# A change to a kernel

A Trainium2 kernel in raw Bass. Each change is traced through the code before it is run; then its result is given, and at the end why.

## The inputs

The reference program's inputs, by name, type and shape:

~~~text
L0_attn_hidden_states: float32 [16, 256, 128]
L0_attn_Wq: float32 [128, 128]
L0_attn_bq: float32 [128]
L0_attn_Wk: float32 [128, 128]
L0_attn_bk: float32 [128]
L0_attn_Wv: float32 [128, 128]
L0_attn_bv: float32 [128]
L0_attn_W1: float32 [128, 128]
L0_attn_b1: float32 [128]
L0_attn_W2: float32 [128, 16]
L0_attn_b2: float32 [16]
L0_ffn_router_w: float32 [32, 128]
L0_ffn_router_bias: float32 [32]
L0_ffn_gate_w: float32 [32, 128, 128]
L0_ffn_up_w: float32 [32, 128, 128]
L0_ffn_down_w: float32 [32, 128, 128]
L0_ffn_sgate_w: float32 [512, 128]
L0_ffn_sup_w: float32 [512, 128]
L0_ffn_sdown_w: float32 [128, 512]
L1_attn_ln1_g: float32 [128]
L1_attn_ln1_b: float32 [128]
L1_attn_ln2_g: float32 [128]
L1_attn_ln2_b: float32 [128]
L1_attn_time_decay: float32 [128]
L1_attn_time_first: float32 [128]
L1_attn_time_mix_k: float32 [128]
L1_attn_time_mix_v: float32 [128]
L1_attn_time_mix_r: float32 [128]
L1_attn_att_Wk: float32 [128, 128]
L1_attn_att_Wv: float32 [128, 128]
L1_attn_att_Wr: float32 [128, 128]
L1_attn_att_Wo: float32 [128, 128]
L1_attn_cm_k: float32 [128]
L1_attn_cm_r: float32 [128]
L1_attn_ffn_Wk: float32 [512, 128]
L1_attn_ffn_Wr: float32 [128, 128]
L1_attn_ffn_Wv: float32 [128, 512]
L1_ffn_shared_w1: float32 [512, 128]
L1_ffn_shared_w2: float32 [128, 512]
L1_ffn_experts_w1: float32 [8, 512, 128]
L1_ffn_experts_w2: float32 [8, 128, 512]
L1_ffn_gate_w: float32 [8, 128]
~~~

## The kernel

This version passes the check below. Parts that the changes do not touch are left out, as marked.

~~~python
import itertools
from contextlib import ExitStack
import numpy as np
import concourse.bass as bass
from concourse import mybir
F32 = mybir.dt.float32
F32R = mybir.dt.float32r
BF16 = mybir.dt.bfloat16
I32 = mybir.dt.int32
ALU = mybir.AluOpType
ACT = mybir.ActivationFunctionType
AX = mybir.AxisListType
P = 128
NB, T = 16, 256
TILES = NB * T // P
GROUPS = 8
TPG = TILES // GROUPS
GW = TPG * P
BPG = GW // T
TPB = T // P
N = TILES * P
HEADS, HD = 16, 8
HR = 32
LO, HI = 16, 16
VC = 2 * HD + 2
PARTS = 3
HQ = 4
E0, K0, SH0 = 32, 4, 4
E1, K1, CH1 = 8, 2, 4
ROWS0 = -(-(K0 * TILES // 2 + E0 - 1) // TPG) * GW
ROWS1 = -(-(K1 * TILES // 2 + E1 - 1) // TPG) * GW
CH_RWKV = 4
RWKV_IN = ("ln1_g", "ln1_b", "ln2_g", "ln2_b", "time_decay", "time_first", "time_mix_k", "time_mix_v", "time_mix_r",
           "cm_k", "cm_r", "att_Wk", "att_Wv", "att_Wr", "att_Wo", "ffn_Wr")
LN_EPS = 1e-5
STD_EPS = 1e-6
ROOT_SEED = 1597463007.0
ROOT_STEPS = 3
FROM = 1
XPARTS = 4
NEVER = -1e38
OUTSIDE = -3e38
def at(tile, start, size=P):
    return tile[:, bass.ds(start, size)]
def pipelined(eng, n, step):
    assert n % 2 == 0
    step(0, 0)
    with eng.Fori(0, n // 2 - 1) as i2:
        step(i2 * 2 + 1, 1)
        step(i2 * 2 + 2, 0)
    step(n - 1, 1)
    step(n, 0)
def is_at(i, n):
    return isinstance(i, int) and i == n
def groups(eng, group):
    group(0, True)
    with eng.Fori(1, GROUPS) as g:
        group(g, False)
def together(*streams):
    streams = list(streams)
    while streams:
        for x in list(streams):
            if next(x, streams) is streams:
                streams.remove(x)
class Chain:
    def __init__(self, eng, sem, base=0):
        self.eng, self.sem, self.base, self.n = eng, sem, base, 0
    def mark(self, ins):
        self.n += 1
        ins.then_inc(self.sem, 1)
    def wait(self):
        self.eng.wait_ge(self.sem, FROM + self.base + self.n)
    def link(self, ins):
        self.mark(ins)
        self.wait()
def build(nc, a, out):
    top = ExitStack()
# ... lines 78 to 85 stand in the diff
                ready.append(nc.alloc_semaphore(f"ready_{next(serial)}"))
                engines[i % len(engines)].sem_inc(ready[-1], FROM)
            nc.all_engine_barrier()
        def semaphore(name):
# ... lines 90 to 105 stand in the diff
        ident = keep("ident", P)
        ones = keep("ones", P)
        stats = keep("stats", TILES * 6)
        mean = keep("mean", TILES)
        rstd = keep("rstd", TILES)
        spread = keep("spread", TILES)
        root_tmp = keep("root_tmp", 2 * TILES)
        g_stats, g_mv = keep("g_stats", TPG * 6), keep("g_mv", TPG * 2)
        g_rstd, g_var = (keep(n, TPG) for n in ("g_rstd", "g_var"))
        scale_y1, shift_y1, shift_x1 = (keep(n, TILES) for n in ("scale_y1", "shift_y1", "shift_x1"))
        rows_of0, weight0 = keep("rows_of0", TILES * K0, I32), keep("weight0", K0 * TILES)
        ys0 = nc.dram_tensor("e0_ys1", (ROWS0, P), F32, kind="Internal").ap()
        zeros = keep("zeros", P)
        sorted_rows = [[nc.dram_tensor(f"e{layer}_xs{i}", (n, P), F32, kind="Internal").ap() for i in range(2)]
                       for layer, n in enumerate((ROWS0, ROWS1))]
        rows_cleared = [nc.alloc_semaphore(f"e{layer}_rows_cleared") for layer in range(2)]
        def merge_stats(c, st, mean_, var_, tmp_, count):
            s = st.rearrange("p (t s) -> p t s", s=6)
            c.mark(nc.vector.tensor_tensor(mean_, s[:, :, 1], s[:, :, 4], ALU.add))
            c.link(nc.vector.tensor_tensor(tmp_, s[:, :, 1], s[:, :, 4], ALU.subtract))
            c.mark(nc.vector.tensor_scalar(mean_, mean_, 0.5, None, ALU.mult))
            c.link(nc.vector.tensor_tensor(tmp_, tmp_, tmp_, ALU.mult))
            c.mark(nc.vector.tensor_tensor(var_, s[:, :, 2], s[:, :, 5], ALU.add))
            c.link(nc.vector.tensor_scalar(tmp_, tmp_, count / 2, None, ALU.mult))
            c.link(nc.vector.tensor_tensor(var_, var_, tmp_, ALU.add))
        def merge_steps(c, st, mean_, var_, tmp_, count):
            s = st.rearrange("p (t s) -> p t s", s=6)
            c.mark(nc.vector.tensor_tensor(mean_, s[:, :, 1], s[:, :, 4], ALU.add))
            c.mark(nc.vector.tensor_tensor(tmp_, s[:, :, 1], s[:, :, 4], ALU.subtract))
            yield
            c.wait()
            c.mark(nc.vector.tensor_scalar(mean_, mean_, 0.5, None, ALU.mult))
            c.mark(nc.vector.tensor_tensor(tmp_, tmp_, tmp_, ALU.mult))
            c.mark(nc.vector.tensor_tensor(var_, s[:, :, 2], s[:, :, 5], ALU.add))
            yield
            c.wait()
            c.mark(nc.vector.tensor_scalar(tmp_, tmp_, count / 2, None, ALU.mult))
            yield
            c.wait()
            c.mark(nc.vector.tensor_tensor(var_, var_, tmp_, ALU.add))
            yield
            c.wait()
        def inverse_root_steps(c, y, v, tmp):
            c.mark(nc.vector.tensor_scalar(y.bitcast(I32), v.bitcast(I32), -0.5, ROOT_SEED, ALU.mult, ALU.add))
            yield
            for _ in range(ROOT_STEPS):
                c.wait()
                c.mark(nc.vector.tensor_tensor(tmp, y, y, ALU.mult))
                yield
                c.wait()
                c.mark(nc.vector.scalar_tensor_tensor(tmp, tmp, -0.5, v, ALU.mult, ALU.mult))
                yield
                c.wait()
                c.mark(nc.vector.scalar_tensor_tensor(y, tmp, 1.5, y, ALU.add, ALU.mult))
                yield
            c.wait()
        def inverse_root(c, y, v, tmp):
            for _ in inverse_root_steps(c, y, v, tmp):
                pass
        def merged_root(c, st, mean_, rstd_, tmp_):
            merge_stats(c, st, mean_, rstd_, tmp_, P // 2)
            c.link(nc.vector.tensor_scalar(tmp_, rstd_, 1.0 / P, LN_EPS, ALU.mult, ALU.add))
            inverse_root(c, rstd_, tmp_, root_tmp[:, 0:rstd_.shape[1]])
        def group_root_steps(c, st, mv, rstd_, var_, tmp):
            for t in range(TPG):
                c.mark(nc.vector.bn_aggr(mv[:, 2 * t:2 * t + 2], st[:, t * 6:t * 6 + 6]))
            yield
            c.wait()
            c.mark(nc.vector.tensor_scalar(var_[:, :], mv[:, :].rearrange("p (t s) -> p t s", s=2)[:, :, 1], LN_EPS, None,
                                           ALU.add))
            yield
            c.wait()
            yield from inverse_root_steps(c, rstd_[:, :], var_[:, :], tmp)
        def group_stats(c, src, st):
            for t in range(TPG):
                c.mark(nc.vector.bn_stats(st[:, t * 6:t * 6 + 6], src[:, t * P:(t + 1) * P]))
        def group_root(c, src, st, mv, rstd_, var_):
            group_stats(c, src, st)
            c.wait()
            for _ in group_root_steps(c, st, mv, rstd_, var_, root_tmp[:, 0:TPG]):
                pass
        def residual_norm(dve, c, g, y, normed):
            group_root(c, y, g_stats, g_mv, g_rstd, g_var)
            for t in range(TPG):
                cols = slice(t * P, (t + 1) * P)
                last = nc.vector.tensor_scalar(y[:, cols], y[:, cols], g_mv[:, 2 * t:2 * t + 1], g_rstd[:, t:t + 1],
                                               ALU.subtract, ALU.mult)
            last.then_inc(normed, 1)
        def residual_add(pool, g, normed, added):
            pool.wait_ge(normed, FROM + g + 1)
            nc.gpsimd.tensor_tensor(at(x_tok, g * GW, GW), at(x_tok, g * GW, GW),
                                    at(y_tok, g * GW, GW), ALU.add).then_inc(added, 1)
        def transposes(pe, src, banks, ready, done, evacuated, which):
            for g in which:
                pe.wait_ge(ready, FROM + g + 1)
                if g >= 2:
                    pe.wait_ge(evacuated, FROM + g - 1)
                for t in range(TPG):
                    o = (g * TPG + t) * P
                    last = nc.tensor.transpose(banks[g % 2][:, t * P:(t + 1) * P], src[:, o:o + P], ident[:, :])
                last.then_inc(done, 1)
        with ExitStack() as s:
            x_loaded = [semaphore("x_loaded") for _ in range(XPARTS)]
            made = semaphore("constants_made")
            with nc.Block() as block:
                @block.sync
                def _(sp):
                    per = NB // XPARTS
                    for i in range(XPARTS):
                        sp.dma_start(x_tok[:, i * per * T:(i + 1) * per * T].rearrange("p (b u c) -> p b u c", u=TPB, c=P),
                                     a["x"][i * per:(i + 1) * per].rearrange("b (u p) c -> p b u c", p=P)).then_inc(
                                         x_loaded[i], 16)
                @block.vector
                def _(dve):
                    nc.vector.memset(ones[:, :], 1.0)
                    nc.vector.memset(zeros[:, :], 0.0)
                @block.gpsimd
                def _(pool):
                    nc.gpsimd.memset(ident[:, :], 0.0).then_inc(made, 1)
                    pool.wait_ge(made, FROM + 1)
# ... lines 226 to 238 stand in the diff
    ident, ones = env["ident"], env["ones"]
    phase = ExitStack()
    with phase:
        def sb(name, cols, dt=F32, rows=P):
            return phase.enter_context(nc.sbuf_tensor(name, [rows, cols], dt))
        PR = 2 * HR
        proj = {"q": sb("proj_q", N, rows=PR), "k": sb("proj_k", N, rows=PR)}
        pstat = {w: sb(f"pstat_{w}", NB * 6, rows=PR) for w in "qk"}
        pmean = {w: sb(f"pmean_{w}", NB, rows=PR) for w in "qk"}
        pvar = {w: sb(f"pvar_{w}", NB, rows=PR) for w in "qk"}
        ptmp = sb("ptmp", NB, rows=PR)
        v_tok = sb("v_tok", N)
        q_parts = sb("q_parts", N, F32R)
        pick = sb("pick", HEADS * P, F32R)
        pick_made, rows_cleared = env["plain_semaphore"]("pick_made"), env["plain_semaphore"]("rows_cleared")
        with ExitStack() as s:
            def tb(name, cols, dt=F32, rows=P):
                return s.enter_context(nc.sbuf_tensor(name, [rows, cols], dt))
            sem = lambda n: env["semaphore"](n)
            ps = [s.enter_context(nc.psum_tensor(f"ps{i}", [P, GW], F32)) for i in range(8)]
            w = {n: tb(f"w_{n}", P) for n in ("Wv", "W1")}
            w_qk = tb("w_qk", 2 * P)
            b_qk = tb("b_qk", 2 * P)
            w2 = tb("w2", PR)
            b = {n: tb(f"b_{n}", 1) for n in ("bv", "b1")}
            b2 = tb("b2", 1, rows=PR)
            h_fm = tb("h_fm", N)
            qk_tok = tb("qk_tok", LO * 2 * P)
            rows_fm = {"q": h_tok, "k": y_tok}
            v_fm, v_cent = tb("v_fm", GW), tb("v_cent", GW)
            gelu = {x: tb(f"gelu_{x}", GW) for x in "qk"}
            part_weight = tb("part_weight", 1)
            vstat, vmean = tb("vstat", BPG * 6), tb("vmean", BPG)
            weights, cleared = sem("weights"), sem("w2_cleared")
            WLOADS = len(w) + len(b) + 4 + 4
            stats_done, self_done = sem("stats_done"), sem("dve_done")
            rows_ready, fm_ps, fm_sb = sem("rows_ready"), sem("fm_ps"), sem("fm_sb")
            v_ps, v_sb = sem("v_ps"), sem("v_sb")
            qk_ps, qk_sb, turned_ps, turned_sb = map(sem, ("qk_ps", "qk_sb", "turned_ps", "turned_sb"))
            up_ps = {x: sem(f"up_{x}_ps") for x in "qk"}
            up_sb = {x: sem(f"up_{x}_sb") for x in "qk"}
            pr_ps = {x: sem(f"pr_{x}_ps") for x in "qk"}
            pr_sb = {x: sem(f"pr_{x}_sb") for x in "qk"}
            pstats_done = sem("pstats_done")
            v_self, centred, vt_ps, vt_sb = sem("v_self"), sem("centred"), sem("vt_ps"), sem("vt_sb")
            NQ, GPH, HT = LO // 2, GROUPS // 2, TILES // 2
            NTURN = 2 * HEADS // TPG
            up = {"q": ps[3], "k": ps[4]}
            down = {"q": ps[5], "k": ps[6]}
            with nc.Block() as block:
                @block.sync
                def _(sp):
                    for n in w:
                        sp.dma_start(w[n][:, :], a[n]).then_inc(weights, 16)
                    for n in b:
                        sp.dma_start(b[n][:, :], a[n]).then_inc(weights, 16)
                    for i, n in enumerate("qk"):
                        sp.dma_start(w_qk[:, i * P:(i + 1) * P], a["W" + n]).then_inc(weights, 16)
                        sp.dma_start(b_qk[:, i * P:(i + 1) * P],
                                     a["b" + n].rearrange("c o -> o c").partition_broadcast(P)).then_inc(weights, 16)
                    sp.wait_ge(cleared, FROM + 4)
                    for r in range(2):
                        sp.dma_start(w2[:, r * HR:r * HR + HEADS], a["W2"]).then_inc(weights, 16)
                        sp.dma_start(b2[r * HR:r * HR + HEADS, :], a["b2"]).then_inc(weights, 16)
                    for rows, done in zip(env["sorted_rows"], env["rows_cleared"]):
                        for x in rows:
                            sp.dma_start(x.rearrange("(p n) c -> p n c", p=P),
                                         env["zeros"][:, :].unsqueeze(1).broadcast_to([P, x.shape[0] // P, P])).then_inc(
                                             done, 16)
                @block.gpsimd
                def _(pool):
                    nc.gpsimd.memset(w2[:, :], 0.0).then_inc(cleared, 1)
                    nc.gpsimd.memset(b2[:, :], 0.0).then_inc(cleared, 1)
                    pool.wait_ge(cleared, FROM + 2)
                    nc.gpsimd.memset(part_weight[0:P // 2, :], 1.0).then_inc(cleared, 1)
                    nc.gpsimd.memset(part_weight[P // 2:P, :], 0.5).then_inc(cleared, 1)
                @block.tensor
                def _(pe):
                    env["transposes"](pe, h_tok, ps[6:8], rows_ready, fm_ps, fm_sb, range(GPH))
                    pe.wait_ge(weights, FROM + WLOADS * 16)
# ... lines 319 to 369 left out
                def _(act):
# ... lines 371 to 405 left out
                def _(dve):
# ... lines 407 to 441 left out
                    for _ in row_roots(0):
# ... lines 443 to 452 left out
                    for n, _ in enumerate(row_roots(1)):
# ... lines 454 to 462 left out
                    def centre(g):
# ... lines 464 to 478 left out
                        dve.sem_inc(centred, 1)
# ... lines 480 to 497 left out
        with ExitStack() as s:
# ... lines 499 to 533 left out
            with nc.Block() as block:
                @block.vector
                def _(dve):
# ... lines 537 to 616 left out
                def _(act):
                    act.sem_inc(qk_sb, AHEAD)
# ... lines 619 to 663 left out
                def _(pool):
# ... lines 665 to 667 left out
                    pool.sem_inc(parted, AHEAD)
# ... lines 669 to 722 left out
                def _(pe):
                    pe.sem_inc(qk_ps, AHEAD)
# ... lines 725 to 799 left out
def routed(nc, a, env, layer):
    x_tok, y_tok, h_tok, ident = (env[n] for n in ("x_tok", "y_tok", "h_tok", "ident"))
    stats, mean, rstd, spread = (env[n] for n in ("stats", "mean", "rstd", "spread"))
    gated = layer == 0
    E, K, SH, WE = ((E0, K0, SH0, WE0), (E1, K1, CH1, WE1))[layer]
    pre = f"e{layer}_"
# ... lines 806 to 819 left out
    if gated:
        assert ROWS == ROWS0
        ys.append(env["ys0"])
    OVER = NP - 1 if gated else NP
    with ExitStack() as s:
# ... lines 825 to 889 left out
        h_ready, fm_ps, fm_sb, lo_sb, logit_ps, logit_sb = map(
            sem, ("h_ready", "fm_ps", "fm_sb", "lo_sb", "logit_ps", "logit_sb"))
        shifted, exped, mask_ready, counted, summed, ranked, placed, owner_ready, owner_ps = map(
            sem, ("shifted", "exped", "mask_ready", "counted", "summed", "ranked", "placed", "owner_ready", "owner_ps"))
        dve_own, gate_ps, up_ps, silu_ready, hidden_ready, sum_ps, sum_out = map(
            sem, ("dve_own", "gate_ps", "up_ps", "silu_ready", "hidden_ready", "sum_ps", "sum_out"))
        scattered = [plain(f"scattered{i}") for i in range(GROUPS)]
        loaded = [sem(f"loaded{i}") for i in range(XB)]
        stored = [sem(f"stored{i}") for i in range(YB)]
        gathered = [plain(f"gathered{i}") for i in range(GB)]
        x_ps, x_sb, first_ps, t_silu, t_hidden, h_ps, h_sb, y_ps, y_sb = map(
            sem, ("x_ps", "x_sb", "first_ps", "t_silu", "t_hidden", "h_ps", "h_sb", "y_ps", "y_sb"))
        combined, own = sem("combined"), sem("own")
        c_loaded = sem("c_loaded") if gated else None
        normed, x_ready = sem("normed"), sem("x_ready")
        x_stats_done = sem("x_stats_done") if gated else sem("out_stored")
        def tile(x, t):
            return x[:, t * P:(t + 1) * P]
        def group(x, g):
            return x[:, g * GW:(g + 1) * GW]
        with nc.Block() as block:
            @block.sync
            def _(sp):
                sp.dma_start(router[:, :], a["router" if gated else "gate_w1"]).then_inc(small, 16)
                if gated:
                    sp.dma_start(bias[:, :], a["router_bias"].partition_broadcast(P)).then_inc(small, 16)
                for i, (n, c) in enumerate(SPLIT):
                    sp.dma_start(w_stage[i][:, :], a[n]).then_inc(staged, 16)
                sp.dma_start(w_down[:, :], a["sdown0" if gated else "sw2"]).then_inc(big, 16)
                WC = E // 4 * WE
                for i in range(4):
                    sp.dma_start(w_all[:, i * WC:(i + 1) * WC],
                                 a["w0" if gated else "w1"][:, i * WC:(i + 1) * WC]).then_inc(big, 16)
                if gated:
                    for n in RWKV_IN:
                        sp.dma_start(env["c_in"][n][:, :], a[n]).then_inc(c_loaded, 16)
                sp.wait_ge(lo_made, FROM + len(SPLIT))
                for n in range(QUADS + LAG):
                    if n < QUADS:
                        part, q = divmod(n, JQ)
                        if q == 0:
                            for g in range(part * GPP, (part + 1) * GPP):
                                sp.wait_ge(scattered[g], 16 * TPG * K)
                        if n >= XB:
                            sp.wait_ge(x_ps, FROM + n - XB + 1)
                        sp.dma_start(x_rows[n % XB][:, :].rearrange("p (t c) -> p t c", c=P),
                                     xs[part][q * GW:(q + 1) * GW].rearrange("(t p) c -> p t c", p=P)).then_inc(
                                         loaded[n % XB], 16)
                    if n >= LAG:
                        m = n - LAG
                        sp.wait_ge(y_sb, FROM + m + 1)
                        sp.dma_start(ys[m // JQ][m % JQ * GW:(m % JQ + 1) * GW].rearrange("(t p) c -> p t c", p=P),
                                     y_rows[m % YB][:, :].rearrange("p (t c) -> p t c", c=P)).then_inc(stored[m % YB], 16)
                if not gated:
                    for g in range(GROUPS):
                        sp.wait_ge(x_ready, FROM + g + 1)
                        sp.dma_start(env["out"][g * BPG:(g + 1) * BPG].rearrange("b (u p) c -> p b u c", p=P),
                                     group(x_tok, g).rearrange("p (b u c) -> p b u c", u=TPB, c=P)).then_inc(
                                         x_stats_done, 16)
                    sp.wait_ge(x_stats_done, FROM + 16 * GROUPS)
                else:
                    for i in range(YB):
                        sp.wait_ge(stored[i], FROM + 16 * ((QUADS - 1 - i) // YB + 1))
                    sp.wait_ge(c_loaded, FROM + 16 * len(RWKV_IN))
            @block.gpsimd
            def _(pool):
                nc.gpsimd.memset(ones_bf[:, :], 1.0).then_inc(constants, 1)
                nc.gpsimd.memset(later[:, :], -1.0).then_inc(constants, 1)
                nc.gpsimd.memset(one_row[:, :], 1.0).then_inc(constants, 1)
                flow3 = flow[:, :].rearrange("p (e t) -> p e t", t=PT)
                nc.gpsimd.memset(flow3[:, :, 0:1], 0.0).then_inc(constants, 1)
                nc.gpsimd.memset(flow3[:, :, 1:PT], 1.0).then_inc(constants, 1)
                nc.gpsimd.iota(tile_start[:, 0:1], pattern=[[P * P, 1]], base=0, channel_multiplier=P,
                               allow_small_or_imprecise_dtypes=True).then_inc(constants, 1)
                pool.wait_ge(constants, FROM + 6)
                nc.gpsimd.affine_select(out=later[:, :], in_=later[:, :], compare_op=ALU.is_ge, fill=0.0, base=0,
                                        pattern=[[-1, P]], channel_multiplier=1).then_inc(constants, 1)
                for i, (n, c) in enumerate(SPLIT):
                    pool.wait_ge(staged, FROM + 16 * len(SPLIT))
                    nc.gpsimd.tensor_copy(w_hi[n][:, :], w_stage[i][:, :]).then_inc(hi_made, 1)
# ... lines 970 to 975 stand in the diff
                    for t in range(part * PT, (part + 1) * PT):
                        for k in range(K):
                            nc.gpsimd.indirect_dma_start(
                                out=xs[part], out_offset=bass.IndirectOffsetOnAxis(ap=rows_of[:, t * K + k:t * K + k + 1], axis=0),
                                in_=tile(h_tok, t), in_offset=None, bounds_check=ROWS - 1).then_inc(scattered[t // TPG], 16)
                        if (t + 1) * K % 8 == 0:
                            pool.wait_ge(scattered[t // TPG], 16 * K * (t % TPG + 1))
                for part in range(OVER):
                    last = (part + 1) * JQ
                    for i in range(YB):
                        pool.wait_ge(stored[i], FROM + 16 * ((last - 1 - i) // YB + 1))
                    for t in range(part * PT, (part + 1) * PT):
                        if t >= GB:
                            pool.wait_ge(combined, FROM + t - GB + 1)
                        for k in range(K):
                            nc.gpsimd.indirect_dma_start(
                                out=got[t % GB][:, k * P:(k + 1) * P], out_offset=None, in_=ys[part],
                                in_offset=bass.IndirectOffsetOnAxis(ap=rows_of[:, t * K + k:t * K + k + 1], axis=0),
                                bounds_check=ROWS - 1).then_inc(gathered[t % GB], 16)
                        g = t // TPG
                        if t % TPG == TPG - 1 and g % GPP:
                            env["residual_add"](pool, g - 1, normed, x_ready)
                    env["residual_add"](pool, (part + 1) * GPP - 1, normed, x_ready)
            @block.tensor
            def _(pe):
                def turn(g):
                    if g >= NORMED:
                        pe.wait_ge(h_ready, FROM + g + 1 - NORMED)
                    pe.wait_ge(fm_sb, FROM + g)
                    for t in range(TPG):
                        last = nc.tensor.transpose(ps_t[:, t * P:(t + 1) * P], tile(h_tok, g * TPG + t), ident[:, :])
                    last.then_inc(fm_ps, 1)
                def route(g):
                    if g == 0:
                        pe.wait_ge(small, FROM + (32 if gated else 16))
                    pe.wait_ge(fm_sb, FROM + g + 1)
                    i = g % GPP
                    if i == 0 and g:
                        pe.wait_ge(owner_ps, FROM + g // GPP)
                        pe.wait_ge(table_read, FROM + g // GPP)
                    for t in range(TPG):
                        last = nc.tensor.matmul(ps_l[:, (i * TPG + t) * E:(i * TPG + t + 1) * E],
                                                h_fm[g][:, t * P:(t + 1) * P], router[:, :], start=True, stop=True)
                    last.then_inc(logit_ps, 1)
                def totals(part):
                    if part == 0:
                        pe.wait_ge(constants, FROM + 7)
                    pe.wait_ge(mask_ready, FROM + part + 1)
                    nc.tensor.matmul(ps_count[:, 0:PE_COLS], ones_bf[:, :], M.rearrange("p t e -> p e t"),
                                     start=True, stop=True).then_inc(counted, 1)
                def ranks(part):
                    pe.wait_ge(summed, FROM + part + 1)
                    nc.tensor.matmul(ps_count[:, 0:PE_COLS], later[:, :], mask[:, :], start=True, stop=True).then_inc(ranked, 1)
                def owners(part):
                    pe.wait_ge(owner_ready, FROM + part + 1)
                    nc.tensor.matmul(ps_l[0:1, 0:P], owner[:, :], ident[:, :], start=True, stop=True).then_inc(owner_ps, 1)
                def products(dst, name, o, g):
                    wh, wl = w_hi[name][:, o:o + P], w_lo[name][:, o:o + P]
                    nc.tensor.matmul(dst, wl, h_hi[g][:, :], start=True, stop=False)
                    nc.tensor.matmul(dst, wh, h_lo[g][:, :], start=False, stop=False)
                    return nc.tensor.matmul(dst, wh, h_hi[g][:, :], start=False, stop=True)
                def shared_first(n):
                    g, i = divmod(n, SH)
                    if n == 0:
                        pe.wait_ge(lo_made, FROM + len(SPLIT))
                    if i == 0:
                        pe.wait_ge(lo_sb, FROM + g + 1)
                    pe.wait_ge(hidden_ready, FROM + max(n - 1, 0))
                    if gated:
                        products(ps_gu[n % 2][:, 0:GW], "sgate0", i * P, g).then_inc(gate_ps, 1)
                        products(ps_gu[n % 2][:, GW:2 * GW], "sup0", i * P, g).then_inc(up_ps, 1)
                    else:
                        products(ps_up[n % 2][:, :], "sw1", i * P, g).then_inc(up_ps, 1)
                def shared_second(n):
                    g, i = divmod(n, SH)
                    if n == 0:
                        pe.wait_ge(big, FROM + 16 * 5)
                    if i == 0:
                        pe.wait_ge(sum_out, FROM + max(g - len(ps_sum) + 1, 0))
                    pe.wait_ge(hidden_ready, FROM + n + 1)
# ... lines 1056 to 1099 left out
                cols = [[pe.alloc_register(f"{pre}col{i}_{t}") for t in range(TPG)] for i in range(3)]
# ... lines 1101 to 1190 left out
            def _(act):
# ... lines 1192 to 1301 left out
            def _(dve):
# ... lines 1303 to 1340 left out
                def choose(part):
# ... lines 1342 to 1359 left out
                    dve.sem_inc(mask_ready, 1)
# ... lines 1361 to 1368 left out
                def bases(part):
# ... lines 1370 to 1379 left out
                    dve.sem_inc(summed, 1)
                def place(part):
# ... lines 1382 to 1392 left out
                    dve.sem_inc(placed, 1)
                    c.link(nc.vector.tensor_reduce(owner[:, :], below[:, :], axis=AX.X, op=ALU.add))
                    c.link(nc.vector.tensor_scalar(owner[:, :], owner[:, :], float(E - 1), float(WE), ALU.min, ALU.mult))
                    dve.sem_inc(owner_ready, 1)
                def table(part):
                    dve.wait_ge(owner_ps, FROM + part + 1)
                    c.link(nc.vector.tensor_copy(tile_cols[:, part * JT:(part + 1) * JT], ps_l[0:1, 0:JT]))
                    dve.sem_inc(table_read, 1)
# ... lines 1401 to 1425 left out
                dve.sem_inc(y_scaled, 1)
# ... lines 1427 to 1432 left out
                for _ in choose(0):
# ... lines 1434 to 1455 left out
                if gated:
                    for n in range(SU):
# ... lines 1458 to 1460 left out
                        if n < 16:
                            next(second, None)
                        if n == AT_TOTALS - 1:
                            for _ in second:
# ... lines 1465 to 1472 left out
                else:
                    for g in range(1, GROUPS):
# ... lines 1475 to 1481 left out
                        if g == 4:
                            for _ in second:
# ... lines 1484 to 1532 left out
                for n in range(steps):
# ... lines 1534 to 1540 left out
                    if n % (1 if gated else 4) == 0:
                        next(weights, None)
# ... lines 1543 to 1552 left out
def rwkv(nc, a, env):
# ... lines 1554 to 1559 left out
    with ExitStack() as s:
# ... lines 1561 to 1624 left out
        with nc.Block() as block:
            @block.sync
            def _(sp):
# ... lines 1628 to 1631 left out
            def _(dve):
# ... lines 1633 to 1640 left out
                def row_scales(t0, t1):
# ... lines 1642 to 1655 left out
                    dve.sem_inc(scaled1, 1)
                for _ in row_scales(0, TILES // 2):
# ... lines 1658 to 1661 left out
                dve.sem_inc(rests_made, 1)
# ... lines 1663 to 1667 left out
                dve.sem_inc(weights_made, 1)
# ... lines 1669 to 1761 left out
                def gathered_in(j):
# ... lines 1763 to 1775 left out
                    dve.sem_inc(combined, TPG)
# ... lines 1777 to 1850 left out
            def _(act):
# ... lines 1852 to 1862 left out
                def shares(g, src, names_, ready, used):
                    act.wait_ge(ready, FROM + g + 1)
# ... lines 1865 to 1888 left out
                        else:
                            act.wait_ge(prod_ready, FROM + g)
                            nc.scalar.activation(gate[:, :], ps_f[j % 2][:, :], ACT.Tanh, scale=0.5).then_inc(f_sb, 1)
                        if i:
                            act.wait_ge(f_sb, FROM + j)
                            nc.scalar.activation(kk[i - 1][:, :], kk[i - 1][:, :], ACT.Square).then_inc(squared, 1)
                def exps(g):
                    act.wait_ge(gaps_made, FROM + g + 1)
                    e = ex[g % 2]
                    nc.scalar.activation(e[:, 0:GW], gaps[:, :], ACT.Relu, bias=turn_back[:, :])
                    nc.scalar.activation(e[:, GW:2 * GW], gaps[:, :], ACT.Relu, scale=-1.0)
                    nc.scalar.activation(e[:, 2 * GW:3 * GW], gaps[:, :], ACT.Relu, bias=turn_at[:, :], scale=-1.0)
                    nc.scalar.activation(e[:, 3 * GW:4 * GW], gaps[:, :], ACT.Relu).then_inc(widened, 1)
                    act.wait_ge(widened, FROM + g + 1)
                    nc.scalar.activation(e[:, :], e[:, :], ACT.Exp, scale=-1.0).then_inc(exped, 1)
                def rows_mid(g):
                    act.wait_ge(scaled2, FROM + g + 1)
                    for t in range(TPG):
                        last = nc.scalar.activation(tile(y_tok, g, t), tile(h_tok, g, t), ACT.Identity,
                                                    bias=shift2[:, t:t + 1], scale=g_rstd[:, t:t + 1])
                    last.then_inc(rows2, 1)
                def turned_mid(g):
                    act.wait_ge(fm2_ps, FROM + g + 1)
                    act.wait_ge(f_mixed, FROM + 2 * max(g - 1, 0))
                    nc.scalar.activation(b3(xc[g % 2][:, :], W1T)[:, :, 1:W1T], b3(ps_t[1][:, :]), ACT.Identity,
                                         bias=vec["ln2_b"][:, :], scale=vec["ln2_g"][:, :]).then_inc(xc_ready, 1)
                def front_norm_y(g):
                    act.wait_ge(front_scaled, FROM + 1)
                    for t in range(TPG):
                        last = nc.scalar.activation(tile(y_tok, g, t), tile(y_tok, g, t), ACT.Identity,
                                                    bias=col(shift_y1, g, t), scale=col(scale_y1, g, t))
                    last.then_inc(front_normed, 1)
                def front_norm_x(g):
                    act.wait_ge(front_ready, FROM + g // 2 + 1)
                    for t in range(TPG):
                        last = nc.scalar.activation(tile(h_tok, g, t), tile(x_tok, g, t), ACT.Identity,
                                                    bias=col(shift_x1, g, t), scale=col(x_rstd, g, t))
                    last.then_inc(front_rows, 1)
                def tail_normed(j):
                    g = GPP + j
                    act.wait_ge(t_scaled, FROM + j + 1)
                    for t in range(TPG):
                        last = nc.scalar.activation(tile(y_tok, g, t), tile(y_tok, g, t), ACT.Identity,
                                                    bias=t_shift[:, t:t + 1], scale=t_rstd[:, t:t + 1])
                    last.then_inc(t_normed, 1)
                rows_in(0)
                turned_in(0)
                act.wait_ge(rests_made, FROM + 1)
                for n in range(GROUPS + 2):
                    if n < GROUPS:
                        kvr_in(n)
                    if n + 1 < GROUPS:
                        rows_in(n + 1)
                    if 0 <= n - 1 < GPP:
                        tail_normed(n - 1)
                    if n + 1 < GROUPS:
                        turned_in(n + 1)
                    if n >= 2:
                        feed(n - 2)
                    if n < GROUPS:
                        exps(n)
                    if 0 <= n - 1 < GROUPS:
                        rows_mid(n - 1)
                        turned_mid(n - 1)
                        shares(n - 1, xc, FEEDS, xc_ready, f_mixed).then_inc(shared2, 1)
                    if n == GROUPS - 1:
                        for g in range(GPP - 1):
                            front_norm_y(g)
                    if n == GROUPS:
                        front_norm_y(GPP - 1)
                for g in range(2):
                    front_norm_x(g)
                act.wait_ge(front_rows, FROM + 2)
            @block.gpsimd
            def _(pool):
                for t in range(PT, TILES):
                    if t - PT >= GB:
                        pool.wait_ge(combined, FROM + ((t - PT - GB) // TPG + 1) * TPG)
                    for k in range(K0):
                        nc.gpsimd.indirect_dma_start(
# ... lines 1969 to 1974 stand in the diff
                    pe.wait_ge(ready, FROM + g + 1)
                    pe.wait_ge(read, FROM + g)
                    for t in range(TPG):
                        last = nc.tensor.transpose(bank_[:, t * P:(t + 1) * P], tile(src, g, t), ident[:, :])
                    last.then_inc(done, 1)
                def key_value_gate(g):
                    now, was = (b3(xa[g % 2][:, :], W1T)[:, :, i:i + T] for i in (1, 0))
                    pe.wait_ge(xa_ready, FROM + g + 1)
                    for i, n in enumerate(names):
                        j = 3 * g + i
                        pe.wait_ge(kvr_sb, FROM + max(j - 1, 0))
                        nc.tensor.matmul(ps_kvr[j % 2][:, :], now_W[n][:, :], now, start=True, stop=False)
                        nc.tensor.matmul(ps_kvr[j % 2][:, :], was_W[n][:, :], was, start=False,
                                         stop=True).then_inc(kvr_ps, 1)
                def attention_out(g):
                    pe.wait_ge(wkv_ready, FROM + g + 1)
                    pe.wait_ge(o_sb, FROM + g)
                    for t in range(TPG):
                        o = slice(t * P, (t + 1) * P)
                        last = nc.tensor.matmul(ps_o[:, o], wkv[g % 2][:, o], mats["att_Wo"][:, :], start=True, stop=True)
                    last.then_inc(o_ps, 1)
                def feed_in(g, chunks):
                    for i in chunks:
                        j = FJ * g + i
                        pe.wait_ge(f_mixed, FROM + 2 * g + (2 if i == CH_RWKV else 1))
                        pe.wait_ge(f_sb, FROM + max(j - 1, 0))
                        if i < CH_RWKV:
                            last = nc.tensor.matmul(ps_f[j % 2][:, :], mats["ffn_Wk"][:, i * P:(i + 1) * P], f_mix["k"][:, :],
                                                    start=True, stop=True)
                        else:
                            for t in range(TPG):
                                o = slice(t * P, (t + 1) * P)
                                last = nc.tensor.matmul(ps_f[j % 2][:, o], f_mix["r"][:, o], mats["ffn_Wr"][:, :],
                                                        start=True, stop=True)
                        last.then_inc(f_ps, 1)
                def feed_out(g):
                    pe.wait_ge(prod_ready, FROM + g)
                    for i in range(CH_RWKV):
                        pe.wait_ge(squared, FROM + CH_RWKV * g + i + 1)
                        for t in range(TPG):
                            o = slice(t * P, (t + 1) * P)
                            last = nc.tensor.matmul(ps_v[:, o], kk[i][:, o], mats["ffn_Wv"][:, i * P:(i + 1) * P],
                                                    start=(i == 0 and t == 0), stop=(i == CH_RWKV - 1),
                                                    skip_group_check=True)
                    last.then_inc(v_ps, 1)
                turn(y_tok, 0, rows1, ps_t[0], xa_ready, fm1_ps)
                pe.wait_ge(weights_made, FROM + 1)
                for n in range(GROUPS + 2):
                    if n < GROUPS:
                        key_value_gate(n)
                    if n + 1 < GROUPS:
                        turn(y_tok, n + 1, rows1, ps_t[0], xa_ready, fm1_ps)
                    if n == 2:
                        pe.wait_ge(loaded, FROM + 32)
                    if 0 <= n - 2 < GROUPS:
                        feed_in(n - 2, range(0, 3))
                    if 0 <= n - 1 < GROUPS:
                        attention_out(n - 1)
                    if 0 <= n - 2 < GROUPS:
                        feed_in(n - 2, range(3, FJ))
                        feed_out(n - 2)
                    if 0 <= n - 1 < GROUPS:
                        turn(y_tok, n - 1, rows2, ps_t[1], xc_ready, fm2_ps)
def laid_out(d):
    f = lambda n: np.asarray(d[n])
    c = np.ascontiguousarray
    w = {"x": f("L0_attn_hidden_states")}
    for n in ("Wq", "Wk", "Wv", "W1", "W2"):
        w[n] = f("L0_attn_" + n)
    for n in ("bq", "bk", "bv", "b1", "b2"):
        w[n] = f("L0_attn_" + n).reshape(-1, 1)
    w["router"] = f("L0_ffn_router_w").T
    w["router_bias"] = f("L0_ffn_router_bias").reshape(1, -1)
    gate, up, down = (f("L0_ffn_" + n).transpose(2, 0, 1) for n in ("gate_w", "up_w", "down_w"))
    w["w0"] = np.concatenate([gate, up, down], axis=2).reshape(P, -1)
    w["sgate0"] = f("L0_ffn_sgate_w").T
    w["sup0"] = f("L0_ffn_sup_w").T
    w["sdown0"] = f("L0_ffn_sdown_w").T.reshape(SH0, P, P).transpose(1, 0, 2).reshape(P, -1)
    for n in ("ln1_g", "ln1_b", "ln2_g", "ln2_b", "time_decay", "time_first", "time_mix_k", "time_mix_v",
              "time_mix_r", "cm_k", "cm_r"):
# ... lines 2055 to 2075 left out
~~~

## The check

Each version is built for the chip and then run in the instruction-level simulator with its race detector on. The run must end, and the outputs must be finite and agree with the reference within bounds. A version can fail by a data race, a semaphore race, a deadlock, NaN or inf, wrong values, a read of memory that it has not written, or a refusal by the build. The simulator fills memory that was never written with NaN and refuses most reads of bytes that still belong to an earlier tile. The race detector takes semaphore waits and drains, with what follows from them, as order. Queue order serves between TensorE's matmuls and transposes, except in the row-tile case below; on another engine it does not order a compute instruction's write after an earlier compute instruction's read, whatever the distance. It also counts as data races, when nothing orders them, two engines on one PSUM bank and 32-partition quadrant, reads included; two matmuls from different row tiles of one tiling mode into one bank and quadrant; and two Pool instructions in which different Q7 cores both read or both write the same 16 partitions, the cores being counted from each operand's start partition. A wait on an engine's compute instruction covers its earlier compute instructions. Most reads of SBUF or PSUM bytes last written under another tensor's name are refused, padding included.

## Change 1, to the kernel above

~~~diff
--- before.py
+++ after.py
@@ -78,8 +78,9 @@
     with top:
         def keep(name, cols, dt=F32, rows=P):
             return top.enter_context(nc.sbuf_tensor(name, [rows, cols], dt))
-        ready = []
-        taken = []
+        ready, ready_plain = [], []
+        taken, taken_plain = [], []
+        spent, spent_plain = [], []
         def ready_semaphores(n):
             engines = (nc.sync, nc.scalar, nc.vector, nc.gpsimd, nc.tensor)
             for i in range(n):
@@ -90,16 +91,21 @@
             taken.append(ready.pop())
             return taken[-1]
         def plain_semaphore(name):
-            taken.append(nc.alloc_semaphore(f"{name}_{next(serial)}"))
-            return taken[-1]
-        def clear_semaphores(n):
-            nc.clear_and_free_semaphores(taken + ready)
+            taken_plain.append(ready_plain.pop() if ready_plain else nc.alloc_semaphore(f"plain_{next(serial)}"))
+            return taken_plain[-1]
+        def phase_over():
+            ready.extend(spent)
+            ready_plain.extend(spent_plain)
+            spent[:], spent_plain[:] = taken, taken_plain
             taken.clear()
-            ready.clear()
-            nc.all_engine_barrier()
-            ready_semaphores(n)
+            taken_plain.clear()
+        def renew_semaphores(pool):
+            for x in spent + spent_plain:
+                pool.sem_clear(x)
+            for x in spent:
+                pool.sem_inc(x, FROM)
         serial = itertools.count()
-        ready_semaphores(100)
+        ready_semaphores(120)
         x_tok = keep("x_tok", N)
         y_tok = keep("y_tok", N)
         h_tok = keep("h_tok", N)
@@ -226,13 +232,13 @@
                     nc.gpsimd.affine_select(out=ident[:, :], in_=ident[:, :], compare_op=ALU.not_equal,
                                             fill=1.0, base=0, pattern=[[-1, P]], channel_multiplier=1)
         attention0(nc, a, locals())
-        clear_semaphores(100)
+        phase_over()
         with ExitStack() as c_weights:
             c_in = {n: c_weights.enter_context(nc.sbuf_tensor("c_" + n, [P, a[n].shape[1]], F32)) for n in RWKV_IN}
             routed(nc, a, locals(), 0)
-            clear_semaphores(90)
+            phase_over()
             rwkv(nc, a, locals())
-        clear_semaphores(100)
+        phase_over()
         routed(nc, a, locals(), 1)
 def attention0(nc, a, env):
     x_tok, y_tok, h_tok = env["x_tok"], env["y_tok"], env["h_tok"]
@@ -970,6 +976,8 @@
                     pool.wait_ge(hi_made, FROM + i + 1)
                     nc.gpsimd.tensor_tensor(w_lo[n][:, :], w_stage[i][:, :], w_hi[n][:, :].bitcast(F32),
                                             ALU.subtract).then_inc(lo_made, 1)
+                if gated:
+                    env["renew_semaphores"](pool)
                 pool.wait_ge(cleared, 16 * NP)
                 for part in range(NP):
                     pool.wait_ge(placed, FROM + part + 1)
@@ -1969,6 +1977,7 @@
                             out=got[t % GB][:, k * P:(k + 1) * P], out_offset=None, in_=env["ys0"],
                             in_offset=bass.IndirectOffsetOnAxis(ap=rows_of0[:, t * K0 + k:t * K0 + k + 1], axis=0),
                             bounds_check=ROWS0 - 1).then_inc(gathered[t % GB], 16)
+                env["renew_semaphores"](pool)
             @block.tensor
             def _(pe):
                 def turn(src, g, ready, bank_, read, done):
~~~

### Trace

1. The diff, hunk by hunk.
 - Hunk 1: `ready`, `taken` and the new `spent` each gain a `_plain` twin.
 - Hunk 2: `plain_semaphore` may pop from `ready_plain`. `clear_semaphores` (clear and free, all-engine barrier, fresh set) becomes the build-time `phase_over` and the Pool-issued `renew_semaphores`. The one initial pool grows from 100 to 120.
 - Hunk 3: three `clear_semaphores` calls become `phase_over()`.
 - Hunk 4: in `routed`, if `gated`, Pool renews before `pool.wait_ge(cleared, 16 * NP)`.
 - Hunk 5: in `rwkv`, Pool renews after its gathers.
 - No buffer, PSUM bank or shape changes.

2. Which semaphores does each phase hold? Call the sets A (setup plus attention), R0, W and R1. At the first `phase_over`, `ready.extend(spent)` adds nothing, then `spent[:], spent_plain[:] = taken, taken_plain` copies A, and `taken.clear()` empties the original without touching the copy. R0 pops from the 120 − A left. While routed 0 is traced, `spent` is A, so its Pool clears A only. The sets are disjoint, since A is not yet back in `ready`.

3. Second `phase_over`: A, now renewed, goes back to `ready`, and `spent` is R0. W pops from the end of `ready`, hence A members first. The Pool of `rwkv` clears R0 and never a W member. Third `phase_over`: R0 goes back, `spent` is W. Routed 1 has `gated` false, so W is not renewed, and nothing takes W afterwards. Every reused semaphore has therefore been renewed exactly once.

4. Are the starting values right? `semaphore` users expect FROM = 1, as in `wait_ge(fm_sb, FROM + g)`. Renewal runs `pool.sem_clear(x)` over all, then `pool.sem_inc(x, FROM)` over `spent`: 0, then 1. Plain ones stay at 0. `scattered[g]` is awaited at `16 * TPG * K` without FROM, so 0 is the value it needs. The DMA rule that a semaphore be 0 at first DMA use is kept for the plain set. Both instructions sit on Pool's sequencer, clears first.

5. Can an old-phase wait or increment meet the clear? The old phase ends with its `nc.Block()`. The explicit barrier inside `clear_semaphores` is gone, so the Block's end must carry the order. Setup writes `ones` and `zeros` on Vector with no increment at all, and the sync queue of attention's Block reads `zeros` in a DMA. Attention also reuses SBUF and PSUM between its two `ExitStack` parts with nothing but Block ends printed between them. In the checked kernel that order can only come from the Block end, completion of engine work included. So the previous phase's engine waits and increments precede Pool's clear.

6. The sync queue's DMA increments are not covered by an engine barrier, because a DMA lands its increment later. Which old semaphores are raised by DMA?
 - In attention, `weights` is awaited at `FROM + WLOADS * 16`. The count is 2 + 2 + 4 + 4 = 12 DMAs: w gives 2, b gives 2, the qk loop 4, the r loop 4. All are covered.
 - The row-clearing DMAs may outlive attention. They increment `env["rows_cleared"]`, made by `nc.alloc_semaphore` directly and so never in `taken`. They are not cleared, and routed 0's `wait_ge(cleared, 16 * NP)` stays sound if `cleared` is that entry; its definition is left out.
 - `x_loaded`: four setup loads with no wait in the setup Block. They belong to A and stay outstanding into attention, whose waits are in omitted lines. Attention reads `x_tok`-derived rows in every group, so its readers must wait for all four parts before results exist.

7. DMA increments of R0, cleared in `rwkv`: `small` is awaited at 32 for two loads; `staged` at 16 × len(SPLIT); `big` at 16 × 5 for 1 + 4 loads. `c_loaded` is awaited at `16 * len(RWKV_IN)` by sync. `stored[i]` has its full count awaited in the `else` branch. `scattered[g]` has its full count awaited by sync and also by Pool. `loaded[i]` must be awaited by the consumers of `x_rows`, and `gathered[i]` by the combining lines; both are left out. `ys` stores of the last QUADS depend on all the loads. No late increment is visible.

8. Can the Pool clear in `rwkv` touch a semaphore that `rwkv` itself awaits? `gathered[t % GB]` there comes from the plain pool: attention's returned ones (`pick_made`, `rows_cleared` of attention) first, new ones after that. Those were cleared in routed 0, while R0's `gathered` is still in `spent_plain`. They are different objects, so Pool's gathers in flight at the clear are not disturbed. If attention's `pick_made` was raised by an engine and is later raised by DMA, its value is still 0 at the new first use.

9. Is renewal seen before the next phase uses the semaphore? Renewed A is first awaited in `rwkv`, past the Block end of routed 0. Renewed R0 is first used in routed 1, past the Block end of `rwkv`. Pool issues clear and increment within the Block, before that end.

10. Deadlock: renewal holds no wait. In routed 0 it follows the `lo_made` work and precedes `cleared` and `placed`; it only delays scatters. In `rwkv` it comes last on Pool. No cycle arises.

11. Is 120 enough? `ready.pop()` on an empty list would stop the build. Attention's first part takes 26: 2 + 2 + 3 + 2 + 4 + 8 + 1 + 4. Setup takes 5; the second part is left out. The routed lists printed give 6 + 9 + 7 + 9 + 2 + 1 + 3 = 37, plus at least `small`, `staged`, `big`, `constants`, `hi_made`, `lo_made`, `y_scaled` and `table_read`, plus XB + YB. That is roughly 50 to 60, so A may take about 60 and the sum stays near the limit. The second condition is R0 + W ≤ 120, and the third is W + R1 ≤ 120. None of these totals can be formed. A refusal here rests on unseen lines.

12. Total hardware semaphores: 120, plus 2 for rows cleared, plus plain ones (8 scattered, GB gathered and a few more), against the 256 on the core, of which some are reserved. Earlier the peak was 100 plus plain ones. Room remains.

13. Name check: `env` is `locals()` of `build`, taken after `renew_semaphores` is defined, so both lookups resolve. The lists are mutated in place, so the closures stay bound to the right objects.

14. Weighing: the riskiest new access is Pool's `sem_clear` of the last phase's semaphores without the old explicit barrier. The Block end closes it, together with the full-count waits such as `sp.wait_ge(stored[i], ...)`. The residue is the pool size of 120 and DMA waits in omitted lines. The forecast is a pass.

Verdict before the run: it passes the check (chance of passing: 77 in 100).

### Result

The version deadlocked.

~~~text
DeadlockException: Deadlock detected!
simulate(): machine quiescent with 17 timeline(s) still parked — deadlock:
  core 0 I-12334: parked on SemWait { wait: SyncWait { sync_type: semaphore, id: 160, ant_name: Some("ready_60"), wait_mode: sem_ge_imm, wait_value: Some(7), wait_reg: None }, receive_overhead_ns: 0 }
  core 0 I-12741: parked on Pool's wait for descriptor-ring space: semaphore 235 is at 128 and must reach 384, the software DGE's count for a DMA issued earlier. If it was cleared without a dma_reset, or decremented other than by inc_swdge_sem(mode="sub"), Pool hangs here on hardware too.
  core 0 I-18974: parked on SemWait { wait: SyncWait { sync_type: semaphore, id: 227, ant_name: Some("plain_125"), wait_mode: sem_ge_imm, wait_value: Some(128), wait_reg: None }, receive_overhead_ns: 7 }
[cut]
~~~

## Trying a fix

Pool (I-12741) waits for ring space: semaphore 235 holds 128, but the software DGE counts to 384. The message is cut after three of 17 timelines. Step 8 checked only `rwkv`'s gathers; the fault falls in routed 1. `pool.sem_clear(x)` in `rwkv` clears routed 0's `scattered` and `gathered`, raised by Pool's DMAs, and leaves that count. One of these, at 256 (`scattered` gives 16 × 4 × 4), likely serves routed 1's `scattered`: 16 × 4 × 2 = 128 more makes 384. Plain_125 and ready_60 likely wait behind Pool. No semaphore of Pool's DMAs may be cleared. Fresh ones for both lists are too many, so the eight `scattered` carry on uncleared, with 256 added to routed 1's waits; only `gathered` starts fresh.

~~~diff
--- before.py
+++ after.py
@@ -126,4 +126,5 @@
                        for layer, n in enumerate((ROWS0, ROWS1))]
         rows_cleared = [nc.alloc_semaphore(f"e{layer}_rows_cleared") for layer in range(2)]
+        scattered = [nc.alloc_semaphore(f"scattered{i}") for i in range(GROUPS)]
         def merge_stats(c, st, mean_, var_, tmp_, count):
             s = st.rearrange("p (t s) -> p t s", s=6)
@@ -237,4 +238,5 @@
             c_in = {n: c_weights.enter_context(nc.sbuf_tensor("c_" + n, [P, a[n].shape[1]], F32)) for n in RWKV_IN}
             routed(nc, a, locals(), 0)
+            taken_plain.clear()
             phase_over()
             rwkv(nc, a, locals())
@@ -900,5 +902,5 @@
         dve_own, gate_ps, up_ps, silu_ready, hidden_ready, sum_ps, sum_out = map(
             sem, ("dve_own", "gate_ps", "up_ps", "silu_ready", "hidden_ready", "sum_ps", "sum_out"))
-        scattered = [plain(f"scattered{i}") for i in range(GROUPS)]
+        scattered, scattered_before = env["scattered"], 0 if gated else 16 * TPG * K0
         loaded = [sem(f"loaded{i}") for i in range(XB)]
         stored = [sem(f"stored{i}") for i in range(YB)]
@@ -936,5 +938,5 @@
                         if q == 0:
                             for g in range(part * GPP, (part + 1) * GPP):
-                                sp.wait_ge(scattered[g], 16 * TPG * K)
+                                sp.wait_ge(scattered[g], scattered_before + 16 * TPG * K)
                         if n >= XB:
                             sp.wait_ge(x_ps, FROM + n - XB + 1)
@@ -988,5 +990,5 @@
                                 in_=tile(h_tok, t), in_offset=None, bounds_check=ROWS - 1).then_inc(scattered[t // TPG], 16)
                         if (t + 1) * K % 8 == 0:
-                            pool.wait_ge(scattered[t // TPG], 16 * K * (t % TPG + 1))
+                            pool.wait_ge(scattered[t // TPG], scattered_before + 16 * K * (t % TPG + 1))
                 for part in range(OVER):
                     last = (part + 1) * JQ
~~~

No semaphore raised by the printed Pool DMAs is cleared any more, so Pool's count and the values agree. Each `scattered[g]` ends routed 0 at 256 and routed 1 at 384, as its waits expect. With GB at 4, likely, the last id is near 241, four above the failing version's likely peak. The risks are a wait on `scattered` in left-out lines, which would pass early, and a later fault that the deadlock hid. A pass is likelier. Chance of passing: 80 in 100.

The patched version passed the check.

The pass confirms that Pool no longer stalls once the semaphores that Pool's DMAs raised in routed 0 stay uncleared; the patched version was not run on a chip. It cures the fault and gives up recycling routed 0's `gathered`. "No semaphore of Pool's DMAs may be cleared" is too strong: the message allows a clear with a `dma_reset`. "Fresh ones for both lists are too many", GB and the ids were guesses at left-out lines; by those guesses eight more would end near 249, below 256, so a lack of room was not shown. No run tested the hunks singly.

## Why change 1 failed

The deciding rule comes from the deadlock message: clearing a semaphore that counts software-DGE DMAs without a `dma_reset` can leave Pool hanging when it later waits for descriptor-ring space, because the software DGE's own count stays.

Before the change, plain semaphores were allocated by `nc.alloc_semaphore` and retired by `nc.clear_and_free_semaphores`, whose body is not printed; no printed line applied a bare `sem_clear` to them. A chip would hang too, by the message's own words; not run.

The trace in hindsight. Step 4 went wrong where it rested on this for reused semaphores: "The DMA rule that a semaphore be 0 at first DMA use is kept for the plain set." The value is 0, but the step took it for the only state behind a DMA semaphore, and did not ask whether the software DGE keeps a count of its own.

Step 8 looked only at `rwkv`, where the first recycled plain semaphores come from attention. It never followed R0's plain set into routed 1, although step 3 had it returning. In the failing version `scattered[i]` is `plain(...)` in both layers and is raised by `nc.gpsimd.indirect_dma_start`. That semaphore 235 is a reused one is inferred from 256 + 128 = 384; the message gives no name for it. The diff showed that the bare `sem_clear` was new for such semaphores.

Step 10's "renewal holds no wait... No cycle arises" was also too narrow. Pool waits implicitly for ring space when it issues later indirect DMAs, so a clear can starve it without any cycle among printed waits. Step 14's residue, "the pool size of 120 and DMA waits in omitted lines", leaves out the software DGE's count.

The patched version shows another way out, for `scattered`: carry the count on and raise the later waits by what the earlier phase added.

To carry over. When a change starts clearing and reusing semaphores, separate those raised by DMAs issued from Pool: the software DGE keeps its own count for them, so clearing one without a `dma_reset`, or lowering it other than by `inc_swdge_sem(mode="sub")`, can leave Pool, at a later DMA, waiting for a total that is not reached.
